# Causal attention prologue: buffer initialisation split between GpSimd and VectorE, with a new semaphore

A Trainium2 kernel in raw Bass, reviewed for correctness before it was run.

## The reference

~~~python
import numpy as np
import jax
import jax.numpy as jnp
def _softmax(x, axis=-1):
    return jax.nn.softmax(x, axis=axis)
def _gelu(x):
    return jax.nn.gelu(x, approximate=True)
def _silu(x):
    return jax.nn.silu(x)
def _sigmoid(x):
    return jax.nn.sigmoid(x)
def _layernorm(x, axis=-1, eps=1e-05):
    m = jnp.mean(x, axis=axis, keepdims=True)
    v = jnp.var(x, axis=axis, keepdims=True)
    return (x - m) / jnp.sqrt(v + eps)
def _scatter_add(tgt, idx, src, axis=0):
    return tgt.at[idx].add(src)
def _segment_sum(src, seg, n):
    return jax.ops.segment_sum(src, seg, n)
kernel_name = 'mk_macaron_d2_jaxref_r8_e40b61'
def setup_inputs(seed: int=0):
    np.random.seed(seed)
    _w = jnp.asarray
    def _L0_attn_setup():
        import jax, jax.numpy as jnp
        import numpy as np
        B, S, D = (4, 512, 128)
        H, HD = (16, 64)
        EPS = 1e-06
        def _feature_map(t):
            return jax.nn.elu(t) + 1.0
        key = jax.random.key(seed)
        ks = jax.random.split(key, 9)
        sd = 1.0 / np.sqrt(D)
        x = jax.random.normal(ks[0], (B, S, D), dtype=jnp.float32)
        wq = jax.random.normal(ks[1], (D, H, HD), dtype=jnp.float32) * sd
        bq = jnp.zeros((H, HD), dtype=jnp.float32)
        wk = jax.random.normal(ks[2], (D, H, HD), dtype=jnp.float32) * sd
        bk = jnp.zeros((H, HD), dtype=jnp.float32)
        wv = jax.random.normal(ks[3], (D, H, HD), dtype=jnp.float32) * sd
        bv = jnp.zeros((H, HD), dtype=jnp.float32)
        wo = jax.random.normal(ks[4], (H, HD, D), dtype=jnp.float32) * (1.0 / np.sqrt(H * HD))
        bo = jnp.zeros((D,), dtype=jnp.float32)
        return {'x': x, 'wq': wq, 'bq': bq, 'wk': wk, 'bk': bk, 'wv': wv, 'bv': bv, 'wo': wo, 'bo': bo}
    _L0_attn_in = _L0_attn_setup()
    def _L0_ffn_setup():
        import jax, jax.numpy as jnp
        import numpy as np
        D = 128
        H = 16
        DH = D // H
        DC = D // 4
        HID = 256
        G = 2
        EPG = 4
        E = G * EPG
        TOPK = 2
        EPS = 1e-06
        B, T = (2, 256)
        def _rope_sincos(t, dh):
            inv_freq = 1.0 / 10000.0 ** (jnp.arange(0, dh, 2, dtype=jnp.float32) / dh)
            ang = jnp.arange(t, dtype=jnp.float32)[:, None] * inv_freq[None, :]
            return (jnp.sin(ang), jnp.cos(ang))
        def _apply_rope(x, sin, cos):
            x1 = x[..., ::2]
            x2 = x[..., 1::2]
            r = jnp.stack([x1 * cos - x2 * sin, x1 * sin + x2 * cos], axis=-1)
            return r.reshape(x.shape)
        def _swiglu(x):
            a, b = jnp.split(x, 2, axis=-1)
            return jax.nn.silu(a) * b
        def _rmsnorm(x, w):
            return x * jax.lax.rsqrt(jnp.mean(x * x, axis=-1, keepdims=True) + EPS) * w
        key = jax.random.key(seed)
        ks = jax.random.split(key, 14)
        s = 0.02
        return {'src': jax.random.normal(ks[0], (B, T, D), jnp.float32), 'Wq': jax.random.normal(ks[1], (D, D), jnp.float32) * s, 'Wk_c': jax.random.normal(ks[2], (D, DC), jnp.float32) * s, 'Wv_c': jax.random.normal(ks[3], (D, DC), jnp.float32) * s, 'Wk': jax.random.normal(ks[4], (DC, D), jnp.float32) * s, 'Wv': jax.random.normal(ks[5], (DC, D), jnp.float32) * s, 'Wo': jax.random.normal(ks[6], (D, D), jnp.float32) * s, 'W_shared_in': jax.random.normal(ks[7], (D, 2 * HID), jnp.float32) * s, 'W_shared_out': jax.random.normal(ks[8], (HID, D), jnp.float32) * s, 'W1_shared': jax.random.normal(ks[9], (D, 2 * HID), jnp.float32) * s, 'W2_experts': jax.random.normal(ks[10], (E, HID, D), jnp.float32) * s, 'Wg_gate': jax.random.normal(ks[11], (D, G), jnp.float32) * s, 'We_gate': jax.random.normal(ks[12], (D, E), jnp.float32) * s, 'group_bias': jnp.zeros((G,), jnp.float32), 'expert_bias': jnp.zeros((E,), jnp.float32), 'norm1_w': jnp.ones((D,), jnp.float32), 'norm2_w': jnp.ones((D,), jnp.float32)}
    _L0_ffn_in = _L0_ffn_setup()
    def _L1_attn_setup():
        import jax, jax.numpy as jnp
        import numpy as np
        HIDDEN = 128
        NUM_HEADS = 16
        HEAD_SIZE = 64
        key = jax.random.key(seed)
        ks = jax.random.split(key, 5)
        B, S = (2, 256)
        scale = 1.0 / np.sqrt(HIDDEN)
        x = jax.random.normal(ks[0], (B, S, HIDDEN), dtype=jnp.float32)
        W_qkv = jax.random.normal(ks[1], (HIDDEN, 3 * NUM_HEADS * HEAD_SIZE), dtype=jnp.float32) * scale
        b_qkv = jnp.zeros((3 * NUM_HEADS * HEAD_SIZE,), dtype=jnp.float32)
        W_out = jax.random.normal(ks[2], (NUM_HEADS * HEAD_SIZE, HIDDEN), dtype=jnp.float32) * scale
        b_out = jnp.zeros((HIDDEN,), dtype=jnp.float32)
        return {'x': x, 'W_qkv': W_qkv, 'b_qkv': b_qkv, 'W_out': W_out, 'b_out': b_out}
    _L1_attn_in = _L1_attn_setup()
    def _L1_ffn_setup():
        import jax, jax.numpy as jnp
        import numpy as np
        B, S, D, E, F = (2, 128, 128, 14, 256)
        key = jax.random.key(seed)
        k0, k1, k2, k3 = jax.random.split(key, 4)
        h = jax.random.normal(k0, (B, S, D), jnp.float32)
        gate_w = jax.random.normal(k1, (E, D), jnp.float32) * 0.02
        w1 = jax.random.normal(k2, (E, D, F), jnp.float32) * (1.0 / np.sqrt(D).astype(np.float32))
        b1 = jnp.zeros((E, F), jnp.float32)
        w2 = jax.random.normal(k3, (E, F, D), jnp.float32) * (1.0 / np.sqrt(F).astype(np.float32))
        b2 = jnp.zeros((E, D), jnp.float32)
        return {'h': h, 'gate_w': gate_w, 'w1': w1, 'b1': b1, 'w2': w2, 'b2': b2}
    _L1_ffn_in = _L1_ffn_setup()
    _d = {'L0_attn_x': _L0_attn_in['x'], 'L0_attn_wq': _L0_attn_in['wq'], 'L0_attn_bq': _L0_attn_in['bq'], 'L0_attn_wk': _L0_attn_in['wk'], 'L0_attn_bk': _L0_attn_in['bk'], 'L0_attn_wv': _L0_attn_in['wv'], 'L0_attn_bv': _L0_attn_in['bv'], 'L0_attn_wo': _L0_attn_in['wo'], 'L0_attn_bo': _L0_attn_in['bo'], 'L0_ffn_Wq': _L0_ffn_in['Wq'], 'L0_ffn_Wk_c': _L0_ffn_in['Wk_c'], 'L0_ffn_Wv_c': _L0_ffn_in['Wv_c'], 'L0_ffn_Wk': _L0_ffn_in['Wk'], 'L0_ffn_Wv': _L0_ffn_in['Wv'], 'L0_ffn_Wo': _L0_ffn_in['Wo'], 'L0_ffn_W_shared_in': _L0_ffn_in['W_shared_in'], 'L0_ffn_W_shared_out': _L0_ffn_in['W_shared_out'], 'L0_ffn_W1_shared': _L0_ffn_in['W1_shared'], 'L0_ffn_W2_experts': _L0_ffn_in['W2_experts'], 'L0_ffn_Wg_gate': _L0_ffn_in['Wg_gate'], 'L0_ffn_We_gate': _L0_ffn_in['We_gate'], 'L0_ffn_group_bias': _L0_ffn_in['group_bias'], 'L0_ffn_expert_bias': _L0_ffn_in['expert_bias'], 'L0_ffn_norm1_w': _L0_ffn_in['norm1_w'], 'L0_ffn_norm2_w': _L0_ffn_in['norm2_w'], 'L1_attn_W_qkv': _L1_attn_in['W_qkv'], 'L1_attn_b_qkv': _L1_attn_in['b_qkv'], 'L1_attn_W_out': _L1_attn_in['W_out'], 'L1_attn_b_out': _L1_attn_in['b_out'], 'L1_ffn_gate_w': _L1_ffn_in['gate_w'], 'L1_ffn_w1': _L1_ffn_in['w1'], 'L1_ffn_b1': _L1_ffn_in['b1'], 'L1_ffn_w2': _L1_ffn_in['w2'], 'L1_ffn_b2': _L1_ffn_in['b2']}
    _x0 = _d['L0_attn_x']
    _d['L0_attn_x'] = jax.random.normal(jax.random.fold_in(jax.random.key(seed), 1), (4, 1024, 128), dtype=_x0.dtype)
    del _x0
    return _d
def reference(L0_attn_x, L0_attn_wq, L0_attn_bq, L0_attn_wk, L0_attn_bk, L0_attn_wv, L0_attn_bv, L0_attn_wo, L0_attn_bo, L0_ffn_Wq, L0_ffn_Wk_c, L0_ffn_Wv_c, L0_ffn_Wk, L0_ffn_Wv, L0_ffn_Wo, L0_ffn_W_shared_in, L0_ffn_W_shared_out, L0_ffn_W1_shared, L0_ffn_W2_experts, L0_ffn_Wg_gate, L0_ffn_We_gate, L0_ffn_group_bias, L0_ffn_expert_bias, L0_ffn_norm1_w, L0_ffn_norm2_w, L1_attn_W_qkv, L1_attn_b_qkv, L1_attn_W_out, L1_attn_b_out, L1_ffn_gate_w, L1_ffn_w1, L1_ffn_b1, L1_ffn_w2, L1_ffn_b2):
    def _L0_attn_ref(x, wq, bq, wk, bk, wv, bv, wo, bo):
        import jax, jax.numpy as jnp
        import numpy as np
        B, S, D = (4, 512, 128)
        H, HD = (16, 64)
        EPS = 1e-06
        def _feature_map(t):
            return jax.nn.elu(t) + 1.0
        q = jnp.einsum('nsf,fhd->nshd', x, wq) + bq
        k = jnp.einsum('nsf,fhd->nshd', x, wk) + bk
        v = jnp.einsum('nsf,fhd->nshd', x, wv) + bv
        qm = _feature_map(q)
        km = _feature_map(k)
        kv = jnp.einsum('nshd,nshm->nhmd', km, v)
        z = 1.0 / (jnp.einsum('nlhd,nhd->nlh', qm, jnp.sum(km, axis=1)) + EPS)
        y = jnp.einsum('nlhd,nhmd,nlh->nlhm', qm, kv, z)
        out = jnp.einsum('nlhm,hmf->nlf', y, wo) + bo
        return out
    def _L0_ffn_ref(src, Wq, Wk_c, Wv_c, Wk, Wv, Wo, W_shared_in, W_shared_out, W1_shared, W2_experts, Wg_gate, We_gate, group_bias, expert_bias, norm1_w, norm2_w):
        import jax, jax.numpy as jnp
        import numpy as np
        D = 128
        H = 16
        DH = D // H
        DC = D // 4
        HID = 256
        G = 2
        EPG = 4
        E = G * EPG
        TOPK = 2
        EPS = 1e-06
        B, T = (2, 256)
        def _rope_sincos(t, dh):
            inv_freq = 1.0 / 10000.0 ** (jnp.arange(0, dh, 2, dtype=jnp.float32) / dh)
            ang = jnp.arange(t, dtype=jnp.float32)[:, None] * inv_freq[None, :]
            return (jnp.sin(ang), jnp.cos(ang))
        def _apply_rope(x, sin, cos):
            x1 = x[..., ::2]
            x2 = x[..., 1::2]
            r = jnp.stack([x1 * cos - x2 * sin, x1 * sin + x2 * cos], axis=-1)
            return r.reshape(x.shape)
        def _swiglu(x):
            a, b = jnp.split(x, 2, axis=-1)
            return jax.nn.silu(a) * b
        def _rmsnorm(x, w):
            return x * jax.lax.rsqrt(jnp.mean(x * x, axis=-1, keepdims=True) + EPS) * w
        Bb, Tt, C = src.shape
        q = (src @ Wq).reshape(Bb, Tt, H, DH).transpose(0, 2, 1, 3)
        k = (src @ Wk_c @ Wk).reshape(Bb, Tt, H, DH).transpose(0, 2, 1, 3)
        v = (src @ Wv_c @ Wv).reshape(Bb, Tt, H, DH).transpose(0, 2, 1, 3)
        sin, cos = _rope_sincos(Tt, DH)
        q = _apply_rope(q, sin, cos)
        k = _apply_rope(k, sin, cos)
        attn = jnp.einsum('bhqd,bhkd->bhqk', q, k) / np.sqrt(DH).astype(np.float32)
        attn = jax.nn.softmax(attn, axis=-1)
        sa = jnp.einsum('bhqk,bhkd->bhqd', attn, v)
        sa = sa.transpose(0, 2, 1, 3).reshape(Bb, Tt, C) @ Wo
        x = _rmsnorm(src + sa, norm1_w)
        S = Bb * Tt
        flat = x.reshape(S, C)
        shared = _swiglu(flat @ W_shared_in) @ W_shared_out
        g_probs = jax.nn.softmax(flat @ Wg_gate + group_bias, -1)
        g_idx = jnp.argmax(g_probs, axis=-1)
        e_logits = flat @ We_gate + expert_bias
        e_group = jnp.arange(E) // EPG
        in_group = e_group[None, :] == g_idx[:, None]
        e_probs = jax.nn.softmax(jnp.where(in_group, e_logits, -jnp.inf), -1)
        g_prob = jnp.take_along_axis(g_probs, g_idx[:, None], axis=1)
        p_expert = e_probs * g_prob
        topv, topi = jax.lax.top_k(p_expert, TOPK)
        w = jnp.zeros((S, E), flat.dtype).at[jnp.arange(S)[:, None], topi].set(topv)
        h = _swiglu(flat @ W1_shared)
        routed = jnp.zeros_like(shared)
        for e in range(E):
            routed = routed + h @ W2_experts[e] * w[:, e:e + 1]
        out = x + (shared + routed).reshape(Bb, Tt, C)
        return _rmsnorm(out, norm2_w)
    def _L1_attn_ref(x, W_qkv, b_qkv, W_out, b_out):
        import jax, jax.numpy as jnp
        import numpy as np
        HIDDEN = 128
        NUM_HEADS = 16
        HEAD_SIZE = 64
        B, S, _ = x.shape
        qkv = x @ W_qkv + b_qkv
        qkv = qkv.reshape(B, S, 3 * NUM_HEADS, HEAD_SIZE)
        Q = qkv[:, :, :NUM_HEADS, :]
        K = qkv[:, :, NUM_HEADS:2 * NUM_HEADS, :]
        V = qkv[:, :, 2 * NUM_HEADS:, :]
        scores = jnp.einsum('bqhi,bkhi->bhqk', Q, K) / jnp.sqrt(jnp.float32(HEAD_SIZE))
        mask = jnp.triu(jnp.full((S, S), -10000.0, dtype=scores.dtype), k=1)
        scores = scores + mask
        probs = jax.nn.softmax(scores, axis=-1)
        vals = jnp.einsum('bkhi,bhqk->bqhi', V, probs)
        vals = vals.reshape(B, S, NUM_HEADS * HEAD_SIZE)
        return vals @ W_out + b_out
    def _L1_ffn_ref(h, gate_w, w1, b1, w2, b2):
        import jax, jax.numpy as jnp
        import numpy as np
        B, S, D, E, F = (2, 128, 128, 14, 256)
        Bb, Ss, Dd = h.shape
        x = h.reshape(Bb * Ss, Dd)
        logits = x @ gate_w.T
        probs = jax.nn.softmax(logits, axis=-1)
        top2_p, top2_i = jax.lax.top_k(probs, 2)
        w = top2_p / jnp.maximum(top2_p.sum(-1, keepdims=True), 1e-10)
        hh = jnp.einsum('nd,edf->nef', x, w1) + b1
        hh = jax.nn.gelu(hh, approximate=False)
        all_out = jnp.einsum('nef,efd->ned', hh, w2) + b2
        n = jnp.arange(x.shape[0])
        out0 = all_out[n, top2_i[:, 0]]
        out1 = all_out[n, top2_i[:, 1]]
        moe_out = w[:, 0:1] * out0 + w[:, 1:2] * out1
        result = jnp.clip(x + moe_out, -100.0, 100.0).reshape(Bb, Ss, Dd)
        return result
    x = L0_attn_x
    x = x + 0.5 * _L0_ffn_ref(_layernorm(x, axis=-1), L0_ffn_Wq, L0_ffn_Wk_c, L0_ffn_Wv_c, L0_ffn_Wk, L0_ffn_Wv, L0_ffn_Wo, L0_ffn_W_shared_in, L0_ffn_W_shared_out, L0_ffn_W1_shared, L0_ffn_W2_experts, L0_ffn_Wg_gate, L0_ffn_We_gate, L0_ffn_group_bias, L0_ffn_expert_bias, L0_ffn_norm1_w, L0_ffn_norm2_w)
    x = x + _L0_attn_ref(_layernorm(x, axis=-1), L0_attn_wq, L0_attn_bq, L0_attn_wk, L0_attn_bk, L0_attn_wv, L0_attn_bv, L0_attn_wo, L0_attn_bo)
    x = x + 0.5 * _L0_ffn_ref(_layernorm(x, axis=-1), L0_ffn_Wq, L0_ffn_Wk_c, L0_ffn_Wv_c, L0_ffn_Wk, L0_ffn_Wv, L0_ffn_Wo, L0_ffn_W_shared_in, L0_ffn_W_shared_out, L0_ffn_W1_shared, L0_ffn_W2_experts, L0_ffn_Wg_gate, L0_ffn_We_gate, L0_ffn_group_bias, L0_ffn_expert_bias, L0_ffn_norm1_w, L0_ffn_norm2_w)
    x = x + 0.5 * _L1_ffn_ref(_layernorm(x, axis=-1), L1_ffn_gate_w, L1_ffn_w1, L1_ffn_b1, L1_ffn_w2, L1_ffn_b2)
    x = x + _L1_attn_ref(_layernorm(x, axis=-1), L1_attn_W_qkv, L1_attn_b_qkv, L1_attn_W_out, L1_attn_b_out)
    x = x + 0.5 * _L1_ffn_ref(_layernorm(x, axis=-1), L1_ffn_gate_w, L1_ffn_w1, L1_ffn_b1, L1_ffn_w2, L1_ffn_b2)
    return x
_drawn_inputs = setup_inputs
def setup_inputs(seed=0):
    import zlib
    import numpy as np
    out = dict(_drawn_inputs(seed))
    spreads = {'L0_attn_bq': (0.0, 2.0),
     'L0_attn_bk': (0.0, 2.0),
     'L0_attn_bv': (0.0, 0.1),
     'L0_attn_bo': (0.0, 0.1),
     'L0_ffn_group_bias': (0.0, 0.8),
     'L0_ffn_expert_bias': (0.0, 0.8),
     'L0_ffn_norm1_w': (1.0, 0.2),
     'L0_ffn_norm2_w': (1.0, 0.2),
     'L1_attn_b_qkv': (0.0, 0.1),
     'L1_attn_b_out': (0.0, 0.1),
     'L1_ffn_b1': (0.0, 0.409),
     'L1_ffn_b2': (0.0, 0.299)}
    factors = {'L0_attn_wq': 6.91,
     'L0_attn_wk': 4.683,
     'L0_ffn_Wq': 8.0,
     'L0_ffn_Wk_c': 8.0,
     'L0_ffn_Wv_c': 8.0,
     'L0_ffn_Wk': 8.0,
     'L0_ffn_Wv': 8.0,
     'L0_ffn_Wo': 8.0,
     'L0_ffn_W_shared_in': 5.421,
     'L0_ffn_W_shared_out': 5.377,
     'L0_ffn_W1_shared': 8.0,
     'L0_ffn_W2_experts': 8.0,
     'L0_ffn_Wg_gate': 8.0,
     'L0_ffn_We_gate': 8.0}
    for name, (base, spread) in spreads.items():
        noise = np.random.default_rng([zlib.crc32(name.encode()), seed]).standard_normal(out[name].shape)
        drawn = base * np.exp(spread * noise) if base else spread * noise
        out[name] = jnp.asarray(drawn.astype(out[name].dtype))
    for name, factor in factors.items():
        out[name] = (out[name] * factor).astype(out[name].dtype)
    return out
~~~

## The kernel before

This version passed the check below.

Parts that the change does not touch are left out, as marked.

~~~python
from contextlib import ExitStack
from itertools import count
import numpy as np
import concourse.bass as bass
from concourse import mybir
F32 = mybir.dt.float32
BF16 = mybir.dt.bfloat16
ALU = mybir.AluOpType
ACT = mybir.ActivationFunctionType
AX = mybir.AxisListType
P = 128
BATCH, SEQ, D = 4, 1024, 128
TOKENS = BATCH * SEQ
BT = 512
TPB = BT // P
NBLK = TOKENS // BT
NT = TOKENS // P
HALVES = SEQ // BT
H0, DH = 16, 8
GH = 4
NG = H0 // GH
PARTS = 3
STK = PARTS * PARTS * DH
KMAX = 96
KROWS = KMAX + PARTS
VW = 32
KT = SEQ // P
HID, E0, EPG = 256, 8, 4
GA = 2
H1, HD = 16, 64
NP = H1 // 2
E1, F1 = 14, 256
LN_EPS, RMS_EPS, LIN_EPS = 1e-5, 1e-6, 1e-6
MASK_ROW, MASK_COL = 250.0, -320.0
# ... lines 35 to 47 left out
def build(nc, a, out):
    SEMS.clear()
    with ExitStack() as ctx:
        X = ctx.enter_context(nc.sbuf_tensor("X", [P, NT + TPB, D], F32))
        XN = ctx.enter_context(nc.sbuf_tensor("XN", [P, NT, D], F32))
        XNT = ctx.enter_context(nc.sbuf_tensor("XNT", [P, TOKENS], F32))
        IDN = ctx.enter_context(nc.sbuf_tensor("IDN", [P, P], F32))
        PS = ctx.enter_context(nc.psum_tensor("PS", [P, 8, BT], F32))
        PW = ctx.enter_context(nc.sbuf_tensor("PW", [P, TPB], F32))
        scratch = dict(
            QK=nc.dram_tensor("qk_parts", [2, BATCH * H0, PARTS, DH, SEQ], BF16, kind="Internal").ap(),
            V=nc.dram_tensor("v_heads", [BATCH * NG, SEQ, GH * DH], F32, kind="Internal").ap(),
            O=nc.dram_tensor("o_heads", [BATCH * NG + 1, P, SEQ], F32, kind="Internal").ap(),
# ... lines 61 to 77 left out
STAGES = count()
SEMS = []
def stage(nc, ctx):
    number = next(STAGES)
    def sb(name, shape, dt=F32):
        return ctx.enter_context(nc.sbuf_tensor(f"{name}_{number}", shape, dt))
    def sem(name):
        SEMS.append(nc.alloc_semaphore(f"{name}_{number}"))
# ... lines 86 to 91 left out
def start(nc, a, g):
    X, IDN, PW = g["X"], g["IDN"], g["PW"]
# ... lines 94 to 106 left out
def finish(nc, g, out):
    X = g["X"]
# ... lines 109 to 116 left out
class LayerNorm:
    COPIES = 2 * NBLK + 2
# ... lines 119 to 178 left out
def rope(nc, a, g):
    with ExitStack() as ctx:
        sb, _ = stage(nc, ctx)
        buffers = dict(
            Q=sb("ra_q", [P, 2, GH, SEQ], BF16),
            K=sb("ra_k", [P, 2, GH, SEQ], BF16),
            VA=sb("ra_va", [P, 2, KT, GH, VW]),
            PR=sb("ra_p", [P, 2, GH, BT]),
# ... lines 187 to 189 left out
def rope_project(nc, a, g, buffers):
    XNT, IDN, PS = g["XNT"], g["IDN"], g["PS"]
    DC = a["L0_ffn_Wk_c"].shape[1]
    with ExitStack() as ctx:
# ... lines 194 to 199 left out
        W = sb("rp_W", [P, 5, D])
        ROT = sb("rp_rot", [P, 2, SEQ])
# ... lines 202 to 212 left out
        with nc.Block() as block:
# ... lines 214 to 262 left out
            def _(pool):
                ln.gpsimd(pool)
                Q, K, VA, PR = (buffers[k] for k in ("Q", "K", "VA", "PR"))
# ... lines 266 to 326 left out
def rope_attention(nc, g, buffers):
    IDN, PS, QK, V, O = (g[k] for k in ("IDN", "PS", "QK", "V", "O"))
    ITERS = BATCH * NG
    STEPS = HALVES * KT
    PH = GH // 2
    TILES = PH * KT * HALVES
    LOADS = PH * (PARTS + 1)
    LATE = 3
    REST = [(1, c) for c in range(TILES // 2, TILES)]
    FIRST = [(0, c) for c in range(TILES)]
    BEGIN = [(1, c) for c in range(TILES // 2)]
    PRO = FIRST + BEGIN[:LATE] + [("turn", 0)] + BEGIN[LATE:]
    RING = REST + FIRST[:LATE] + [("turn", 1)] + FIRST[LATE:] + BEGIN[:LATE] + [("turn", 0)] + BEGIN[LATE:]
    assert len(RING) % 3 == 0
    with ExitStack() as ctx:
        sb, sem = stage(nc, ctx)
        Q, K, VA, PR = (buffers[k] for k in ("Q", "K", "VA", "PR"))
# ... lines 344 to 363 left out
        with nc.Block() as block:
# ... lines 365 to 400 left out
            def _(pool):
                def store(n, h, pairs=(0, 1)):
                    pool.wait_ge(s_of, 2 * n + h + 1)
                    for pair in pairs:
                        rows, half = slice(VW * PH * pair, VW * PH * (pair + 1)), (pair + h + 1) % 2
                        pool.dma_start(O[n + (1 if pair < h else 0), rows, half * BT:(half + 1) * BT],
                                       ot[rows, h, :]).then_inc(s_os[h], 16)
                with pool.Fori(0, ITERS) as n:
                    for h in range(2):
# ... lines 410 to 415 left out
            def _(pe):
                def ring(number, place, use, n2, u):
                    if not isinstance(number, int) or number >= 3:
                        pe.wait_ge(s_max, number - 2)
                    if use[0] == "turn":
                        pe.wait_ge(s_mx, n2)
                        pe.transpose(PS[0:PH * KT, 5 + place % 3, 0:P], m[:, use[1], :], IDN[:, :]).then_inc(s_tile, 1)
                    else:
# ... lines 424 to 427 left out
                def scores(n, s, pair, u):
                    ub, step = behind(s, pair, u)
                    pe.wait_ge(s_exp[pair], STEPS * n + s)
                    for j in (PH * pair, PH * pair + 1):
                        mm = pe.matmul(PS[:, j, :], K[0:KROWS, ub, j, (step % KT) * P:(step % KT + 1) * P],
                                       Q[0:KROWS, ub, j, (step // KT) * BT:(step // KT + 1) * BT], start=True, stop=True)
                    mm.then_inc(s_st[pair], 1)
                def weigh(s, u, pairs=(0, 1), start=None):
                    for pair in pairs:
                        ub, step = behind(s, pair, u)
                        for j in (PH * pair, PH * pair + 1):
                            mm = pe.matmul(PS[VW * j:VW * (j + 1), 4, :], VA[:, ub, step % KT, j, :], PR[:, s % 2, j, :],
                                           start=(s % KT == 0) if start is None else start, stop=(s % KT == KT - 1),
                                           skip_group_check=True)
                    mm.then_inc(s_pv, 1)
                pe.wait_ge(s_va, 1)
                weigh(0, 1, start=True)
# ... lines 445 to 471 left out
                for s in range(KT):
# ... lines 473 to 475 left out
                    weigh((s - 1) % STEPS, 0 if s else 1, (1,) if s else (0, 1))
                pe.wait_ge(s_exp[1], STEPS * ITERS + KT)
                weigh(KT - 1, 0, (1,))
            @block.scalar
            def _(act):
# ... lines 481 to 484 left out
                def exps(n, s, pair):
                    e = STEPS * n + s + 1
                    act.wait_ge(s_st[pair], e)
                    act.wait_ge(s_pv, e)
                    act.activation(PR[:, s % 2, PH * pair:PH * (pair + 1), :], PS[:, PH * pair:PH * (pair + 1), :],
                                   ACT.Exp, scale=float(DH) ** -0.5).then_inc(s_exp[pair], 1)
                def output(n, h, rows=slice(0, P)):
                    act.wait_ge(s_pv, STEPS * n + KT * h + 2)
                    act.wait_ge(s_os[h], 32 * n)
                    act.activation(ot[rows, h, :], PS[rows, 4, :], ACT.Copy).then_inc(s_of, 1)
                values(0, 16)
                with act.Fori(0, ITERS // 2) as it:
# ... lines 497 to 511 left out
            def _(dve):
                def read(number, place, use, passes, u, rows):
# ... lines 514 to 526 left out
                    else:
# ... lines 528 to 530 left out
                        if c == TILES - 1:
                            dve.wait_ge(s_max, number + 1)
                            dve.tensor_reduce(m[:, pair, :], mh[:, pair, :, :], AX.X, ALU.max).then_inc(s_mx, 1)
                for i, use in enumerate(PRO):
                    read(i, i, use, 0, 0, 0)
# ... lines 536 to 542 left out
def broadcast_rows(ap, parts, n):
    return bass.AP(ap.tensor, ap.offset, [[0, parts], [1, n]])
def top2(dve, ch, p, w, lower, t1, t2, rank, n, e, part=None):
    def axes(ap, d):
        return bc(ap, [[e, n], d[0], d[1]])
# ... lines 548 to 556 left out
def ffn0(nc, a, g):
    with ExitStack() as ctx:
        sb, _ = stage(nc, ctx)
        LG = sb("f0_lg", [P, NT, GA + E0])
# ... lines 561 to 569 left out
def attention_output(nc, a, g, LG, weights):
    XN, XNT, IDN, PS, PW, O = (g[k] for k in ("XN", "XNT", "IDN", "PS", "PW", "O"))
    G = GA + E0
    with ExitStack() as ctx:
# ... lines 574 to 595 left out
        with nc.Block() as block:
            @block.sync
            def _(sp):
                with sp.Fori(0, BATCH) as b:
                    for u in range(2):
                        sp.wait_ge(s_o, 2 * b)
                        sp.dma_start(ot[:, u, :, :], O[bass.ds(NG * b + 1, NG), :, u * BT:(u + 1) * BT].rearrange(
                            "g p s -> p g s")).then_inc(s_ot[u], 16)
                wi, ws, w2, n2, low = (weights[k] for k in ("wi", "ws", "w2", "n2", "low"))
                sp.dma_start(wi[:, 0, :], a["L0_ffn_W_shared_in"]).then_inc(s_ew, 16)
# ... lines 606 to 614 left out
            def _(pe):
                with pe.Fori(0, BATCH) as b:
                    blocks = [(u, 4 * u, 2 * b + u) for u in range(2)]
                    for u, bank, n in blocks:
                        pe.wait_ge(s_ot[u], 16 * (b + 1))
                        pe.wait_ge(s_lg, 2 * b)
                        for j in range(TPB):
# ... lines 622 to 685 left out
            def _(act):
                act.dma_start(wo[:, :], a["L0_ffn_Wo"]).then_inc(s_w, 16)
                act.dma_start(wg[:, 0:GA], a["L0_ffn_Wg_gate"]).then_inc(s_w, 16)
                act.dma_start(wg[:, GA:G], a["L0_ffn_We_gate"]).then_inc(s_w, 16)
# ... lines 690 to 709 left out
def experts0(nc, g, LG, weights):
    X, XN, XNT, PS, PW = (g[k] for k in ("X", "XN", "XNT", "PS", "PW"))
    FT = HID // P
    EB = BT // D
    HB = E0 // EB
    UNITS = [(k, f) for k in range(2) for f in range(FT)]
    assert len(UNITS) == TPB
    with ExitStack() as ctx:
        sb, sem = stage(nc, ctx)
        wi, ws, w2, n2, low = (weights[k] for k in ("wi", "ws", "w2", "n2", "low"))
        W = sb("e0_w", [P, NT, E0])
# ... lines 721 to 745 left out
        with nc.Block() as block:
# ... lines 747 to 796 left out
            def _(pool):
                with pool.Fori(0, NBLK) as n:
# ... lines 799 to 801 left out
                    pool.tensor_tensor(X[:, bass.ds(TPB * n, TPB), :], X[:, bass.ds(TPB * n, TPB), :], z[:, :, :],
                                       ALU.add).then_inc(s_x, 1)
            @block.vector
            def _(dve):
# ... lines 806 to 833 left out
                with dve.Fori(0, BATCH) as b:
                    for u in range(2):
# ... lines 836 to 854 left out
                        dve.wait_ge(s_r, n + 1)
                        dve.wait_ge(s_x, n)
                        for j in range(TPB):
                            dve.scalar_tensor_tensor(z[:, j, :], y[:, j, :], r[:, j:j + 1], n2[:, :],
                                                     ALU.mult, ALU.mult).then_inc(s_z, 1)
def linear_attention(nc, a, g):
    X, XNT, IDN, PS = (g[k] for k in ("X", "XNT", "IDN", "PS"))
    C = H1 * HD
    CB = C // BT
    PB = BT // P
    SB = 3
    RB = 3
    CHUNKS = 4
    DENOM = NP + 2
    LATE = 3
    TURN, MULTIPLY = 3, 5
    with ExitStack() as ctx:
# ... lines 872 to 889 left out
        G = sb("la_g", [P, NP, D])
# ... lines 891 to 912 left out
        with nc.Block() as block:
            @block.sync
            def _(sp):
                for w, name in ((wk, "wk"), (wv, "wv"), (wq, "wq")):
                    sp.dma_start(w[:, :], a["L0_attn_" + name].rearrange("f h d -> f (h d)")).then_inc(s_w, 16)
                sp.dma_start(wo[:, :, :], a["L0_attn_wo"].rearrange("(p h) m f -> (h m) p f", h=2)).then_inc(s_w, 16)
                sp.dma_start(bq[:, :], a["L0_attn_bq"].rearrange("(p h) d -> (h d) p", h=2),
                             allow_slow_non_contiguous=True).then_inc(s_w, 16)
# ... lines 921 to 929 left out
            def _(pe):
# ... lines 931 to 933 left out
                with pe.Fori(0, BATCH) as b:
                    pe.wait_ge(s_x, b + 1)
                    def project_kv(t):
                        for k, w in enumerate((wk, wv)):
                            pe.wait_ge(s_rd, 2 * (KT * b + t) - (1 - k if t else 0))
                            for c in range(CB):
                                mm = pe.matmul(PS[:, CB * k + c, :], xs[:, t * P:(t + 1) * P], w[:, c * BT:(c + 1) * BT],
# ... lines 941 to 955 left out
                    def project(k):
                        c, p = divmod(k, NP)
                        if k == 0:
                            pe.wait_ge(s_rd, 2 * KT * (b + 1))
                        if k >= RB:
                            pe.wait_ge(s_qm, HALVES * NP * b + k - RB + 1)
# ... lines 962 to 1014 left out
            def _(act):
                ln.scalar(act)
                act.activation(xs[:, :], XNT[:, 0:SEQ], ACT.Copy).then_inc(s_x, 1)
                act.wait_ge(s_w, 11 * 16)
                with act.Fori(0, BATCH) as b:
                    for t in range(KT):
                        i = KT * b + t
                        act.wait_ge(s_rd, 2 * i + 1)
                        act.activation(ek[:, t % 2, :], tk[:, t % 2, :], ACT.Exp).then_inc(s_ex, 1)
                        act.wait_ge(s_ex, i + 1)
# ... lines 1025 to 1048 left out
                    order(project, between, lambda c: output(0) if c else None, lambda c, p: None)
                    act.activation(xs[:, :], XNT[:, bass.ds(SEQ * ((b + 1) % BATCH), SEQ)], ACT.Copy).then_inc(s_x, 1)
                    output(1)
            @block.gpsimd
# ... lines 1053 to 1055 left out
            def _(dve):
# ... lines 1057 to 1059 left out
                with dve.Fori(0, BATCH) as b:
                    for t in range(KT + 1):
                        i = KT * b + t
                        if t < KT:
                            dve.wait_ge(s_pj, 2 * i + 1)
                            dve.tensor_tensor(tk[:, t % 2, :].rearrange("p (k c) -> p k c", k=CB), PS[:, 0:CB, :],
                                              bkv[:, 0, :].rearrange("p (k c) -> p k c", k=CB), ALU.add).then_inc(s_rd, 1)
                            dve.wait_ge(s_pj, 2 * i + 2)
                            dve.wait_ge(s_kv, i - RB + 1 if t >= RB else KT * b)
                            dve.tensor_tensor(vt[:, t % RB, :, 0:P],
                                              PS[:, CB:2 * CB, :].rearrange("p k (q c) -> p (k q) c", c=P),
                                              bkv[:, 1, :].rearrange("p (q c) -> p q c", c=P), ALU.add).then_inc(s_rd, 1)
                        if t:
                            dve.wait_ge(s_rd, 2 * i)
                            dve.wait_ge(s_re, i)
                            dve.scalar_tensor_tensor(km[:, (t - 1) % RB, :], ek[:, (t - 1) % 2, :], 1.0,
# ... lines 1076 to 1115 left out
def ffn1(nc, a, g):
    X, XN, XNT, IDN, PS = (g[k] for k in ("X", "XN", "XNT", "IDN", "PS"))
    FT = F1 // P
    COPY, LOGITS, MAXIMA, EXP, SOFTMAX, RANK, PICK, WEIGH = range(8)
    LINKS = 14
    HEAD = 2
    with ExitStack() as ctx:
# ... lines 1123 to 1141 left out
        W = sb("f1_w", [P, 2, TPB, E1])
# ... lines 1143 to 1148 left out
        with nc.Block() as block:
# ... lines 1150 to 1166 left out
            def _(pe):
                ln.tensor(pe)
                def route(n1):
                    pe.wait_ge(s_x, n1 + 1)
                    pe.wait_ge(s_d, n1)
                    for j in range(TPB):
# ... lines 1173 to 1207 left out
            def _(act):
                ln.scalar(act)
                act.activation(xs[:, :], XNT[:, 0:BT], ACT.Copy).then_inc(s_x, 1)
                act.wait_ge(s_t, 1)
                act.activation(gT[:, :], PS[:, 7, 0:E1], ACT.Copy).then_inc(s_gt, 1)
# ... lines 1213 to 1217 left out
                with act.Fori(0, NBLK // 2) as it:
                    for u in range(2):
                        n = 2 * it + u
                        for e in range(E1):
# ... lines 1222 to 1227 left out
                            if e == COPY:
                                act.wait_ge(s_l, n + 1)
                                act.activation(xs[:, :], XNT[:, bass.ds(BT * ((n + 1) % NBLK), BT)],
                                               ACT.Copy).then_inc(s_x, 1)
                            if e == EXP:
                                exps(n + 1)
# ... lines 1234 to 1237 left out
            def _(dve):
# ... lines 1239 to 1265 left out
                dve.wait_ge(s_h0, 80)
                dve.wait_ge(ln.copied, ln.COPIES)
                with dve.Fori(0, NBLK // 2) as it:
                    for u in range(2):
# ... lines 1270 to 1288 left out
def causal(nc, a, g):
    with ExitStack() as ctx:
        sb, _ = stage(nc, ctx)
        YT = sb("ca_yt", [P, BATCH + 1, SEQ])
        causal_attention(nc, a, g, YT)
        causal_output(nc, a, g, YT)
def causal_attention(nc, a, g, YT):
    XNT, IDN, PS = (g[k] for k in ("XNT", "IDN", "PS"))
    ITERS = BATCH * NP
    STEPS = [(qc, kt) for qc in range(HALVES) for kt in range(TPB * (qc + 1))]
    NS = len(STEPS)
    TILES = [(h, t, c) for h in range(2) for t in range(KT) for c in range(t // TPB + 1)]
    VTILES = [range(0, 3), range(3, 6), range(6, KT)]
    PREP = ([("q", 0), ("q", 1), ("k", 0), ("k", 1)] + [("v", i) for i in range(len(VTILES))]
            + [("t", i) for i in range(len(TILES))] + [("m", 0)])
    OUT = {2: ("z", 1), 5: ("y", 1), TPB + 2: ("z", 0), TPB + 6: ("y", 0)}
    CHUNKS = 8
    ADDS = [sum(kt > 0 for _, kt in STEPS[:s]) for s in range(NS + 1)]
    LEAD = 3
# ... lines 1308 to 1312 left out
    USES = sum(map(len, RING))
    PRO = len(PREP)
    PLACE = {use: i for i, use in enumerate(x for uses in RING for x in uses)}
    AT = {i: use for use, i in PLACE.items()}
    QKS = PREP[:4]
    assert USES % 3 == 0
    assert all(PLACE["y", i] - PLACE["z", i] > CHUNKS + 1 for i in range(2))
    with ExitStack() as ctx:
# ... lines 1321 to 1326 left out
        tri = sb("ca_tri", [P, 3, P])
        trb = sb("ca_trb", [P, 3, P], BF16)
        ones = sb("ca_ones", [P, HD])
        xs = sb("ca_xs", [P, 2, SEQ])
        Q = sb("ca_q", [P, 2, 2, SEQ])
        K = sb("ca_k", [P, 2, 2, SEQ])
        qb = sb("ca_qb", [P, 2, SEQ], BF16)
        kb = sb("ca_kb", [P, SEQ], BF16)
        VA = sb("ca_v", [P, 2, KT, P])
        PR = sb("ca_p", [P, 3, 2, BT])
        S = sb("ca_s", [P, 2, 2, BT])
        ot = sb("ca_ot", [P, BT])
        su = sb("ca_su", [P, BT])
        z = sb("ca_z", [P, BT])
        on = sb("ca_on", [P, BT])
        mh = sb("ca_mh", [P, 2 * KT, HALVES])
        m = sb("ca_m", [P, 2 * KT])
        nm = sb("ca_nm", [2 * KT, P])
        s_wl = [sem(f"ca_w_loaded{u}") for u in range(2)]
        s_mr = [sem(f"ca_max_rows{u}") for u in range(2)]
        s_wo = [sem(f"ca_wo_loaded{u}") for u in range(2)]
        (s_c, s_set, s_x, s_ring, s_rd, s_mx, s_st, s_exp, s_pv, s_ot,
         s_full, s_first, s_sum, s_z, s_on) = (
            sem("ca_" + n) for n in (
                "constants", "set", "x_ready", "ring_filled", "ring_read", "m_ready", "scores_ready",
                "exp_done", "pv_done", "o_copied",
                "qk_copied", "first_exps", "exps_added", "z_ready", "o_divided"))
        SETS = 14
        def number(n, use):
            return PRO + USES * n + PLACE[use]
        def behind(n, qc):
            return HALVES * n if qc else HALVES * n + 1
        def added(n, qc):
            return ADDS[NS] * n + (0 if qc else ADDS[TPB]) + 2
        lower, upper = slice(0, HD), slice(HD, P)
        with nc.Block() as block:
            @block.sync
            def _(sp):
                sp.dma_start(tri[:, :, :], a["c_masks"]).then_inc(s_c, 16)
                wout = a["L1_attn_W_out"].rearrange("(p c) f -> p c f", p=NP)
                wqkv = a["L1_attn_W_qkv"].rearrange("f (t p c) -> p f t c", t=3, p=NP)
                bias = a["L1_attn_b_qkv"].rearrange("(t p c) -> p c t", t=3, p=NP)
                def load(n, u):
                    sp.dma_start(w[:, u, :, :], wqkv[n]).then_inc(s_wl[u], 16)
                    sp.dma_start(bqk[:, u, :], bias[n, :, 0:2], allow_slow_non_contiguous=True).then_inc(s_wl[u], 16)
                    row = bias[n, :, 2:3]
                    sp.dma_start(bv[:, u, :], bass.AP(row.tensor, row.offset, [[0, P], [1, P]])).then_inc(s_wl[u], 16)
                def max_rows(reads, u):
                    sp.wait_ge(s_rd, reads)
                    for h in range(2):
                        sp.dma_start(Q[HD * (1 - h):HD * (1 - h) + 1, u, h, :].rearrange("o (t p) -> o t p", p=P),
# ... lines 1378 to 1381 left out
                with sp.Fori(0, ITERS // 2) as it:
                    for u in range(2):
                        n = 2 * it + u
                        sp.wait_ge(s_rd, PRO + USES * n)
                        load((n + 2) % NP, u)
                        sp.dma_start(wo[:, u, :], wout[n % NP]).then_inc(s_wo[u], 16)
                        max_rows(number(n, ("m", 0)) + 1, 1 - u)
                for u in range(2):
# ... lines 1390 to 1392 left out
            def _(pe):
                ln.tensor(pe)
                def turn(num, place, use, u, rd_k):
                    kind, i = use
                    bank = 5 + place % 3
                    if not isinstance(num, int) or num >= 3:
                        pe.wait_ge(s_rd, num - 2)
                    if kind in "qk":
                        mm = pe.matmul(PS[:, bank, :], w[:, u, "qk".index(kind), :], xs[:, u, i * BT:(i + 1) * BT],
# ... lines 1402 to 1406 left out
                    elif kind == "t":
                        if i == 0:
                            pe.wait_ge(s_rd, rd_k)
                        h, t, c = TILES[i]
                        width = min(BT, (t + 1) * P - c * BT)
# ... lines 1412 to 1422 left out
                    else:
                        mm = pe.matmul(PS[:, bank, :], wo[:, u, :], on[:, :], start=True, stop=True)
                    mm.then_inc(s_ring, 1)
                def span(s):
                    qc, kt = STEPS[s]
                    return max(0, kt * P - qc * BT)
                def scores(n, s, u):
                    qc, kt = STEPS[s]
                    off, diagonal = span(s), kt >= qc * TPB
                    pe.wait_ge(s_exp, NS * n + s)
                    for h in range(2):
                        bank = 2 * (s % 2) + h
                        mm = pe.matmul(PS[:, bank, off:BT], K[:, u, h, kt * P:(kt + 1) * P],
                                       Q[:, u, h, qc * BT + off:(qc + 1) * BT], start=True, stop=not diagonal)
                        if diagonal:
                            mm = pe.matmul(PS[:, bank, off:off + P], trb[:, 0, :], trb[:, 2, :], start=False, stop=True)
                    mm.then_inc(s_st, 1)
                def weigh(n, s, u):
                    qc, kt = STEPS[s]
                    off, last = span(s), s + 1 == NS or STEPS[s + 1][0] != qc
                    if kt == 0:
                        pe.wait_ge(s_ot, HALVES * n + qc)
                    pe.wait_ge(s_exp, NS * n + s + 2)
                    for h in range(2):
                        mm = pe.matmul(PS[HD * h:HD * (h + 1), 4, off:BT], VA[:, u, kt, HD * h:HD * (h + 1)],
                                       PR[:, s % 3, h, off:BT], start=(kt == 0), stop=last, skip_group_check=True)
                    mm.then_inc(s_pv, 1)
                pe.wait_ge(s_c, 16)
                pe.wait_ge(s_set, SETS)
                pe.wait_ge(s_wl[0], 48)
                pe.wait_ge(s_x, 1)
                for i, use in enumerate(PREP):
                    if use[0] == "m":
                        pe.wait_ge(s_mx, 1)
                    turn(i, i, use, 0, PREP.index(("k", 1)) + 1)
                with pe.Fori(0, ITERS // 2) as it:
                    for u in range(2):
                        n = 2 * it + u
                        for s in range(NS):
                            if s == 0:
                                pe.wait_ge(s_mr[u], 32 * (it + 1))
                            scores(n, s, u)
                            for i, use in enumerate(RING[s] + [None]):
                                if s and i == len(RING[s]) // 2:
                                    weigh(n, s - 1, u)
                                if use is None:
                                    continue
                                kind, half = use
                                if use == ("q", 0):
                                    pe.wait_ge(s_wl[1 - u], 48 * (it + 1 + u))
                                    pe.wait_ge(s_x, n + 2)
                                elif kind == "m":
                                    pe.wait_ge(s_mx, n + 2)
                                elif kind == "z":
                                    pe.wait_ge(s_sum, added(n, half))
# ... lines 1478 to 1488 left out
                turn(PRO + USES * ITERS + 1, PRO + 1, ("y", 1), 1, 0)
            @block.scalar
            def _(act):
                ln.scalar(act)
                act.drain().then_inc(s_exp, 1)
                act.wait_ge(s_c, 16)
                for n1 in range(2):
                    act.activation(xs[:, n1, :], XNT[:, 0:SEQ], ACT.Copy).then_inc(s_x, 1)
                def output(n, qc, steps):
                    act.wait_ge(s_pv, NS * n + steps + 2)
                    act.wait_ge(s_on, HALVES * n + qc + 1)
                    act.activation(ot[:, :], PS[:, 4, :], ACT.Copy).then_inc(s_ot, 1)
                def read(num, place, use, u):
                    kind, i = use
                    t = "qk".index(kind)
                    act.wait_ge(s_ring, num + 1)
                    for h, rows in enumerate((lower, upper)):
                        ins = act.activation((Q, K)[t][rows, u, h, i * BT:(i + 1) * BT], PS[rows, 5 + place % 3, :],
                                             ACT.Identity, bias=bqk[rows, u, t:t + 1])
                    ins.then_inc(s_full, 1)
                act.wait_ge(s_set, SETS)
                for i, use in enumerate(QKS):
                    read(i, i, use, 0)
                with act.Fori(0, ITERS // 2) as it:
                    for u in range(2):
                        n = 2 * it + u
                        for s in range(NS):
                            qc, kt = STEPS[s]
                            off = max(0, kt * P - qc * BT)
                            act.wait_ge(s_st, NS * n + s + 1)
                            act.wait_ge(s_pv, NS * n + s)
                            act.wait_ge(s_sum, ADDS[NS] * n + (ADDS[s - 2] + 2 if s >= 2 else 2 - (2 - s)))
                            act.activation(PR[:, s % 3, :, off:BT], PS[:, 2 * (s % 2):2 * (s % 2) + 2, off:BT],
                                           ACT.Exp, scale=float(HD) ** -0.5).then_inc(s_exp, 1)
                            if kt == 0:
                                act.wait_ge(s_ring, number(n, ("z", qc)) + 1 - (0 if qc else USES))
                                act.wait_ge(s_exp, NS * n + s + 2)
                                act.activation(S[:, qc, :, :], PR[:, s % 3, :, :], ACT.Copy).then_inc(s_first, 1)
                            for use in RING[s]:
                                if use in QKS:
                                    read(number(n, use), PRO + PLACE[use], use, 1 - u)
                            if s == TPB:
                                output(n, 0, TPB)
                            if s == NS - 2:
                                act.wait_ge(s_ring, PRO + USES * n)
                                act.activation(xs[:, u, :], XNT[:, bass.ds(SEQ * ((n + 2) % ITERS // NP), SEQ)],
                                               ACT.Copy).then_inc(s_x, 1)
                        output(n, 1, NS)
            @block.gpsimd
            def _(pool):
                ln.gpsimd(pool)
                pool.wait_ge(s_set, SETS)
                pool.drain().then_inc(s_sum, 2)
                with pool.Fori(0, ITERS) as n:
                    for s, (qc, kt) in enumerate(STEPS):
                        off = max(0, kt * P - qc * BT)
                        if kt == 0:
                            continue
                        pool.wait_ge(s_exp, NS * n + s + 2)
                        if kt == 1:
                            pool.wait_ge(s_first, HALVES * n + qc + 1)
                        else:
                            pool.wait_ge(s_sum, ADDS[NS] * n + ADDS[s] + 2)
                        pool.tensor_tensor(S[:, qc, :, off:BT], S[:, qc, :, off:BT], PR[:, s % 3, :, off:BT],
                                           ALU.add).then_inc(s_sum, 1)
            @block.vector
            def _(dve):
                ln.vector(dve)
                for u in range(2):
                    dve.memset(Q[upper, u, 0, :], 0.0).then_inc(s_set, 1)
                    dve.memset(Q[lower, u, 1, :], 0.0).then_inc(s_set, 1)
                    dve.memset(K[upper, u, 0, :], 1.0).then_inc(s_set, 1)
                    dve.memset(K[lower, u, 1, :], 1.0).then_inc(s_set, 1)
                dve.memset(qb[upper, 0, :], 0.0).then_inc(s_set, 1)
                dve.memset(qb[lower, 1, :], 0.0).then_inc(s_set, 1)
                dve.memset(ones[:, :], 1.0).then_inc(s_set, 1)
                dve.memset(S[:, 1, :, :], 1.0).then_inc(s_set, 1)
                dve.memset(mh[:, :, :], -3e38)
                dve.memset(ot[:, :], 0.0)
                dve.memset(wo[:, 1, :], 0.0)
                dve.memset(YT[:, :, :], 0.0).then_inc(s_set, 1)
                dve.wait_ge(s_c, 16)
                dve.tensor_copy(trb[:, :, :], tri[:, :, :]).then_inc(s_set, 1)
                dve.wait_ge(s_set, SETS)
                dve.drain().then_inc(s_pv, 2)
                def read(num, place, use, u, n, rows=None, qks=0):
                    kind, i = use
                    bank = 5 + place % 3
                    dve.wait_ge(s_ring, num + 1)
                    if use in QKS:
                        dve.wait_ge(s_full, qks + QKS.index(use) + 1)
                        cols = slice(i * BT, (i + 1) * BT)
                        for h, r in enumerate((lower, upper)):
                            ins = dve.tensor_copy(qb[r, h, cols] if kind == "q" else kb[r, cols],
                                                  (Q if kind == "q" else K)[r, u, h, cols])
                    elif kind == "v":
                        t = VTILES[i]
                        ins = dve.tensor_tensor(VA[:, u, t[0]:t[-1] + 1, :],
                                                PS[:, bank, 0:len(t) * P].rearrange("p (j c) -> p j c", j=len(t)),
                                                bc(bv[:, u, :], [[0, len(t)], [1, P]]), ALU.add)
                    elif kind == "t":
# ... lines 1590 to 1597 left out
                    else:
                        dve.wait_ge(s_rd, num)
                        y = YT[:, (n + NP - 1) // NP if i else n // NP + 1, i * BT:(i + 1) * BT]
                        ins = dve.tensor_tensor(y, y, PS[:, bank, :], ALU.add)
                    ins.then_inc(s_rd, 1)
                def invert(num, past, chunk):
                    if chunk < CHUNKS:
                        cols = slice(chunk * BT // CHUNKS, (chunk + 1) * BT // CHUNKS)
                        dve.wait_ge(s_rd, num + 1)
                        dve.reciprocal(z[:, cols], su[:, cols]).then_inc(s_z, 1)
                    else:
                        dve.wait_ge(s_z, CHUNKS * (past + 1))
                        dve.wait_ge(s_ot, past)
                        dve.tensor_tensor(on[:, :], ot[:, :], z[:, :], ALU.mult).then_inc(s_on, 1)
                def maxima(num):
                    dve.wait_ge(s_rd, num)
                    dve.tensor_reduce(m[:, :], mh[:, :, :], AX.X, ALU.max).then_inc(s_mx, 1)
                dve.wait_ge(s_wl[0], 48)
                for i, use in enumerate(PREP):
# ... lines 1617 to 1638 left out
def causal_output(nc, a, g, YT):
    X, IDN, PS = (g[k] for k in ("X", "IDN", "PS"))
    with ExitStack() as ctx:
# ... lines 1642 to 1645 left out
        with nc.Block() as block:
            @block.sync
            def _(sp):
                sp.dma_start(bo[:, :], a["L1_attn_b_out"].rearrange("(f o) -> f o", o=1),
                             allow_slow_non_contiguous=True).then_inc(s_c, 16)
                sp.wait_ge(s_c, 16)
            @block.scalar
            def _(act):
                act.wait_ge(s_c, 16)
                with act.Fori(0, BATCH) as b:
                    for u in range(2):
# ... lines 1657 to 1670 left out
            def _(dve):
                with dve.Fori(0, BATCH) as b:
                    for u in range(2):
# ... lines 1674 to 1676 left out
                        dve.tensor_tensor(xb, xb, PS[:, u, :].rearrange("p (j c) -> p j c", j=TPB),
                                          ALU.add).then_inc(s_a, 1)
def constants():
    dim = np.arange(P) % DH
    inv = np.float32(1.0) / np.float32(10000.0) ** (np.arange(0, DH, 2, dtype=np.float32) / np.float32(DH))
# ... lines 1682 to 1700 left out
_INS = ["L0_attn_x", "L0_attn_wq", "L0_attn_bq", "L0_attn_wk", "L0_attn_bk", "L0_attn_wv", "L0_attn_bv", "L0_attn_wo",
# ... lines 1702 to 1706 left out
def kernel(**inputs):
# ... lines 1708 to 1711 left out
    for name, value in [(n, inputs[n]) for n in _INS] + list(constants().items()):
        array = np.ascontiguousarray(value)
        arrays[f"in_{name}"] = array
        args[name] = nc.dram_tensor(f"in_{name}", array.shape, mybir.dt.from_np(array.dtype), kind="ExternalInput").ap()
    out = nc.dram_tensor("out_0_dram", [BATCH, SEQ, D], F32, kind="ExternalOutput").ap()
# ... lines 1717 to 1720 left out
~~~

## The change

The change takes the constant fills of `Q`, `K`, `qb`, `ones` and `wo` in `causal_attention` off VectorE, which is busy with the layer norm, and runs them on GpSimd once the norm's `rstd` phase is over. The two per-slot fills of each `Q` and `K` region become one strided memset. A new semaphore `s_zero` counts the eight GpSimd fills. `s_set` keeps the five VectorE set-up writes, and the engines that consume the fills wait on both.

~~~diff
--- before.py
+++ after.py
@@ -1344,15 +1344,15 @@
         nm = sb("ca_nm", [2 * KT, P])
         s_wl = [sem(f"ca_w_loaded{u}") for u in range(2)]
         s_mr = [sem(f"ca_max_rows{u}") for u in range(2)]
         s_wo = [sem(f"ca_wo_loaded{u}") for u in range(2)]
-        (s_c, s_set, s_x, s_ring, s_rd, s_mx, s_st, s_exp, s_pv, s_ot,
+        (s_c, s_set, s_zero, s_x, s_ring, s_rd, s_mx, s_st, s_exp, s_pv, s_ot,
          s_full, s_first, s_sum, s_z, s_on) = (
             sem("ca_" + n) for n in (
-                "constants", "set", "x_ready", "ring_filled", "ring_read", "m_ready", "scores_ready",
+                "constants", "set", "zeroed", "x_ready", "ring_filled", "ring_read", "m_ready", "scores_ready",
                 "exp_done", "pv_done", "o_copied",
                 "qk_copied", "first_exps", "exps_added", "z_ready", "o_divided"))
-        SETS = 14
+        SETS, ZEROS = 5, 8
         def number(n, use):
             return PRO + USES * n + PLACE[use]
         def behind(n, qc):
             return HALVES * n if qc else HALVES * n + 1
@@ -1448,8 +1448,9 @@
                                        PR[:, s % 3, h, off:BT], start=(kt == 0), stop=last, skip_group_check=True)
                     mm.then_inc(s_pv, 1)
                 pe.wait_ge(s_c, 16)
                 pe.wait_ge(s_set, SETS)
+                pe.wait_ge(s_zero, ZEROS)
                 pe.wait_ge(s_wl[0], 48)
                 pe.wait_ge(s_x, 1)
                 for i, use in enumerate(PREP):
                     if use[0] == "m":
@@ -1506,8 +1507,9 @@
                         ins = act.activation((Q, K)[t][rows, u, h, i * BT:(i + 1) * BT], PS[rows, 5 + place % 3, :],
                                              ACT.Identity, bias=bqk[rows, u, t:t + 1])
                     ins.then_inc(s_full, 1)
                 act.wait_ge(s_set, SETS)
+                act.wait_ge(s_zero, ZEROS)
                 for i, use in enumerate(QKS):
                     read(i, i, use, 0)
                 with act.Fori(0, ITERS // 2) as it:
                     for u in range(2):
@@ -1536,8 +1538,17 @@
                         output(n, 1, NS)
             @block.gpsimd
             def _(pool):
                 ln.gpsimd(pool)
+                pool.wait_ge(ln.rstd, NBLK)
+                for i, (to, value) in enumerate((
+                        (Q[upper, :, 0, :], 0.0), (Q[lower, :, 1, :], 0.0), (K[upper, :, 0, :], 1.0),
+                        (K[lower, :, 1, :], 1.0), (qb[upper, 0, :], 0.0), (qb[lower, 1, :], 0.0),
+                        (ones[:, :], 1.0), (wo[:, 1, :], 0.0))):
+                    if i:
+                        pool.wait_ge(s_zero, i)
+                    pool.memset(to, value).then_inc(s_zero, 1)
+                pool.wait_ge(s_zero, ZEROS)
                 pool.wait_ge(s_set, SETS)
                 pool.drain().then_inc(s_sum, 2)
                 with pool.Fori(0, ITERS) as n:
                     for s, (qc, kt) in enumerate(STEPS):
@@ -1553,20 +1564,11 @@
                                            ALU.add).then_inc(s_sum, 1)
             @block.vector
             def _(dve):
                 ln.vector(dve)
-                for u in range(2):
-                    dve.memset(Q[upper, u, 0, :], 0.0).then_inc(s_set, 1)
-                    dve.memset(Q[lower, u, 1, :], 0.0).then_inc(s_set, 1)
-                    dve.memset(K[upper, u, 0, :], 1.0).then_inc(s_set, 1)
-                    dve.memset(K[lower, u, 1, :], 1.0).then_inc(s_set, 1)
-                dve.memset(qb[upper, 0, :], 0.0).then_inc(s_set, 1)
-                dve.memset(qb[lower, 1, :], 0.0).then_inc(s_set, 1)
-                dve.memset(ones[:, :], 1.0).then_inc(s_set, 1)
                 dve.memset(S[:, 1, :, :], 1.0).then_inc(s_set, 1)
-                dve.memset(mh[:, :, :], -3e38)
-                dve.memset(ot[:, :], 0.0)
-                dve.memset(wo[:, 1, :], 0.0)
+                dve.memset(mh[:, :, :], -3e38).then_inc(s_set, 1)
+                dve.memset(ot[:, :], 0.0).then_inc(s_set, 1)
                 dve.memset(YT[:, :, :], 0.0).then_inc(s_set, 1)
                 dve.wait_ge(s_c, 16)
                 dve.tensor_copy(trb[:, :, :], tri[:, :, :]).then_inc(s_set, 1)
                 dve.wait_ge(s_set, SETS)
~~~

## The check

The check is the build for the chip, then a run in the instruction-level simulator with its race detector on. The run must end, and the outputs must be finite and agree with the reference within bounds. The ways it can end:

A. it passes
B. a data race: two accesses to the same memory (SBUF, PSUM or DRAM) that nothing orders, a PSUM bank conflict among them
C. a semaphore race: a wait that different increments can meet, or an increment or clear that is not ordered with a wait and can change what the wait sees
D. deadlock or hang: instructions wait on each other for ever, whether the build finds the cycle, the simulator stops, or the run times out
E. NaN or inf turns up in an output or on the way
F. wrong values: finite, but they differ from the reference by more than the check allows
G. a read of memory that was never written or still holds another tile's data, or an access out of bounds
H. the build refuses the kernel: no space, an operand or instruction that the hardware rules do not allow, or a check of the builder such as low-precision accumulation
I. the chip stops the program with an error

## The review, before the run

**Coverage of the fills.** The old VectorE list was four `Q` fills, four `K` fills, two `qb` fills, `ones`, `S`, `mh`, `ot`, `wo` and `YT`.
- GpSimd now writes `Q[upper, :, 0, :]`, `Q[lower, :, 1, :]`, the same two regions of `K`, both `qb` halves, `ones` and `wo[:, 1, :]`. The `:` in the second axis covers both values of `u`.
- VectorE keeps `S`, `mh`, `ot` and `YT`.
- Every region is still written and the values (0.0 and 1.0) are unchanged, so no new unwritten read appears.

**Counts.**
- `SETS` is 5. The increments are `S`, `mh`, `ot`, `YT` and the `trb` copy, which makes five.
- `ZEROS` is 8 and the tuple has eight entries with one increment each.
- The wait before fill `i` is for `i`, which the preceding fills have reached.
- Only GpSimd increments `s_zero` and only VectorE increments `s_set`. Other engines wait only for the final values, so no wait can be met by different increments.
- The semaphore tuple has 16 names and 16 strings, with "zeroed" in third place on both sides.

**PE.** It reads `ones`, `wo[:, 1, :]`, `qb`, `Q` and `K`. Before any `turn` it executes `pe.wait_ge(s_zero, ZEROS)`, so every read is ordered.

**ScalarE.** `read` writes `Q` and `K` at `[lower, u, 0]` and `[upper, u, 1]`. These are disjoint from the fills, and they also follow `act.wait_ge(s_zero, ZEROS)`. A detector that took the bounding range of the strided memset would still see order.

**VectorE.** It has no wait on `s_zero`, which is the first suspicion.
- It copies from the live halves of `Q` and `K` into `qb[lower, 0]`, `qb[upper, 1]` and `kb`. None of these is a filled region.
- Each copy follows `dve.wait_ge(s_full, ...)`. ScalarE raises `s_full` only after its own wait on `s_zero`.
- Its other ring reads follow `s_ring`, which PE raises after `s_zero`.

**SP queue DMAs.** `max_rows` writes row 64 of `Q[:, u, 0]` and row 0 of `Q[:, u, 1]`, both inside filled regions.
- It first waits on `s_rd`, and the chain is fills → `s_zero` → PE → `s_ring` → VectorE → `s_rd`.
- `wo[:, 1, :]` is first loaded at n = 1, after `sp.wait_ge(s_rd, PRO + USES * n)`. That is after both the fill and PE's use at n = 0.

**Earlier implicit order on VectorE.** `mh` and `ot` now raise `s_set` themselves. ScalarE's first write of `ot` and VectorE's first write of `mh` both follow `SETS`.

**Initial credits.**
- `pool.drain().then_inc(s_sum, 2)` still comes after both waits and before any add. The first `z` needs `added(0, 1)` = 2.
- `dve.drain().then_inc(s_pv, 2)` still precedes all of VectorE's ring reads. PE needs those before its first `weigh`, so the two sources of `s_pv` stay ordered.

**Deadlock.** GpSimd waits for `ln.rstd`, its own fills and `s_set`. VectorE needs only the norm and `s_c` to finish its five writes. PE and ScalarE wait on `s_zero` after their norm parts. GpSimd's norm part comes before its new waits, so no cycle appears.

**Instruction legality.** The GpSimd memsets go to SBUF only, start at partition 0 or 64, and use f32 or bf16 with at most two free axes. They touch no PSUM, which the Trainium skill's GPSIMD page forbids. Consecutive GpSimd fills are separated by semaphore waits, and their regions are disjoint.

**Least trusted place.** `pool.wait_ge(ln.rstd, NBLK)` depends on `LayerNorm`, which is not shown.
- If `rstd` is a semaphore raised once per block, it reaches 8 and the wait ends.
- The filled buffers are separate allocations from the norm's.
- If its total were below 8, GpSimd would hang.
- One more allocated semaphore against the 256 on the core, of which some are reserved, is a smaller unknown.

A 0.83, B 0.04, C 0.03, D 0.04, E 0.01, F 0.01, G 0.01, H 0.03, I 0.00

Forecast: A

## The result

The version passed the check.

## Which parts matter

Each of these was run through the same check:

- the change without its part at lines 1452 to 1452 (from `pe.wait_ge(s_wl[0], 48)`) of the kernel before: passed the check
- the change without its part at lines 1540 to 1540 (from `pool.wait_ge(s_set, SETS)`) of the kernel before: deadlocked ("DeadlockException: Deadlock detected! / simulate(): machine quiescent with 5 timeline(s) still parked — deadlock: /   core 0 I-13103: parked on SemWait { wait: SyncWait { sync_type: semaphore, id: 118, ant_name: Some("ca_ring_read_16"), wait_mode: sem_ge_imm, wait_value: Some(32), wait_reg: None }, receive_overhead_ns: 0 }")
- the change without its part at lines 1557 to 1568 (from `for u in range(2):`) of the kernel before: failed with a data race ("RaceCondition: Single-core race (core 0) / WRITE(ca_q_16) without proper synchronization with prior op WRITE(ca_q_16) which is Pool instruction #289, but this WRITE is only synchronized with Pool instructions through #288. / Prior Instruction I-14399 :  PL Memset wait:S[ln_rstd_16]>=8 out=[dt.float32@ca_q_16_set+262144:[[4096, 64], [2048, 2], [1, 1024]]] mode=Const constant=0  update:S[ca_zeroed_16]++1")

## Why

The change moves eight fills to GpSimd. It holds because every fill runs exactly once and each consumer is ordered after the fills, directly or through a chain.

**Who fills what.** VectorE's old list covered `Q`, `K`, `qb`, `ones`, `S`, `mh`, `ot`, `wo[:, 1, :]` and `YT`. GpSimd now has the first four and `wo`; VectorE keeps the rest. The race report prints the first GpSimd fill as `+262144:[[4096, 64], [2048, 2], [1, 1024]]`. A partition row of `Q` is 2 × 2 × 1024 = 4096 elements, so 262144 is partition 64. The fill covers 64 partitions, both `u` slots and 1024 columns, which replaces both trips of the old `for u in range(2):`.

**The old fills had to go.** With the VectorE part left as it was, the run failed with a race on `ca_q_16`. The prior access was the GpSimd memset, instruction #289. The later write was synchronised with Pool only through #288. The second write's engine is not printed. The kept `dve.memset(Q[upper, u, 0, :], 0.0)` fits, because nothing in VectorE's prologue waits on `s_zero`.

**The GpSimd part is what ends the wait.** Without the GpSimd part the run deadlocked with five timelines parked, one on `ca_ring_read_16` for 32.
- In code order, PE stops at `pe.wait_ge(s_zero, ZEROS)` before its first `turn`, and ScalarE stops at its own `s_zero` wait before its first `read`. Nothing raises `s_zero`.
- VectorE's first `read` then waits for `s_ring`, which PE raises, so `s_rd` cannot rise.
- The printed wait for 32 equals `PRO`: 4 + 3 + 24 + 1. It is a later victim, not the holder. Its engine is not printed.

**Counts.** `ZEROS` is 8 for eight entries with one increment each. `SETS` is 5: `S`, `mh`, `ot`, `YT` and the copy into `trb`. A total one too high would hang in the same way (not run).

**PE's own wait is redundant.** The run without `pe.wait_ge(s_zero, ZEROS)` passed. The code shows two other routes.
- The first "t" turn, whose matmul is left out, comes after `pe.wait_ge(s_rd, rd_k)`, with `rd_k` equal to 4. VectorE's four reads each wait on `s_full`, which ScalarE raises only after `act.wait_ge(s_zero, ZEROS)`.
- The first "z" turn of the loop waits for `s_sum` to reach `added(0, 1)` = 2. That credit comes from `pool.drain().then_inc(s_sum, 2)`, which stands after GpSimd's wait for `s_zero`. The later "y" turn, which uses `wo`, follows in PE order.

**DMA into filled buffers.** `max_rows` waits on `s_rd`, which VectorE raises after those chains. The first load of `wo[:, 1, :]` in the lines shown is in the second `u` of trip 0 (n = 1), behind `sp.wait_ge(s_rd, PRO + USES * n)`.

**The wait on the norm.** The race report prints `wait:S[ln_rstd_16]>=8` on the first memset, and `NBLK` is 8. The passing run shows that the count is reached.

**Not settled.** No run drops ScalarE's `s_zero` wait, drops both waits together, drops the `ln.rstd` wait, or drops the waits between fills. By the lines shown, PE's and ScalarE's waits back each other up on the score path: ScalarE's `read` needs `s_ring` from PE, and PE's "t" turns need `s_rd`. Losing both would leave the `qb` fills without a shown order (not run). Whether the change saves time is not shown.

## On a chip

The pass checks order and values but says nothing of speed: the skill's SBUF page says that GpSimd shares an SBUF port pair with VectorE and that the later one to issue can block, so the fills may cost more or less than hoped beside VectorE's work. The GPSIMD page's warning about consecutive Pool instructions is met in the code, which waits on `s_zero` between fills of disjoint regions. No chip run is shown.

## The review in hindsight

The forecast was right. The deciding steps were the coverage list, region by region, with the two `u` slots checked, and the finding that VectorE, with no wait on `s_zero`, copies from `Q` and `K` only after ScalarE raises `s_full` behind its own `s_zero` wait. The deadlock without the GpSimd part and the race with the old fills kept agree with that account.

One step was right but named one route of several. The review rested PE's order on `pe.wait_ge(s_zero, ZEROS)` and sent the `max_rows` chain through it. The run without that line passed. The shown `pe.wait_ge(s_rd, rd_k)` and the `s_sum` credit also carry the order. This did not change the verdict.

Its least trusted place, the wait on `ln.rstd`, was fairly marked as resting on a class that is left out. The race report later printed it as a semaphore waited for 8.

## What to carry to other kernels

When initial fills move to another engine, check both halves of the move: the new engine must raise any count that consumers are ordered behind, directly or through a chain, and the old engine's fills must be gone or ordered with the new ones. Here leaving out the first gave a deadlock, and leaving out the second gave a race between two writes. Follow indirect chains before calling a wait essential: the run without PE's wait passed, because other engines' waits and an initial credit already ordered its reads. In a deadlock report, the printed wait may be a late victim, so trace back in code order to a semaphore that nothing raises far enough or to a cycle of waits.
